# A change to a kernel

A Trainium2 kernel in Tile for eight cores. Each change is traced through the code before it is run; then its result is given, and at the end why.

## The inputs

From the reference program:

~~~python
kernel_name = 'mk_adaln_d1_jaxref_r8_ed7e6e'
~~~

The reference program's inputs, by name, type and shape, before any split over the cores:

~~~text
L0_attn_x: bfloat16 [16, 512, 128]
L0_attn_norm_g: bfloat16 [128]
L0_attn_norm_b: bfloat16 [128]
L0_attn_f_Win: bfloat16 [512, 128]
L0_attn_f_convw: bfloat16 [256, 1, 4]
L0_attn_f_convb: bfloat16 [256]
L0_attn_f_Wx: bfloat16 [40, 256]
L0_attn_f_Wdt: bfloat16 [256, 8]
L0_attn_f_bdt: bfloat16 [256]
L0_attn_f_Alog: bfloat16 [256, 16]
L0_attn_f_D: bfloat16 [256]
L0_attn_f_Wout: bfloat16 [128, 256]
L0_attn_b_Win: bfloat16 [512, 128]
L0_attn_b_convw: bfloat16 [256, 1, 4]
L0_attn_b_convb: bfloat16 [256]
L0_attn_b_Wx: bfloat16 [40, 256]
L0_attn_b_Wdt: bfloat16 [256, 8]
L0_attn_b_bdt: bfloat16 [256]
L0_attn_b_Alog: bfloat16 [256, 16]
L0_attn_b_D: bfloat16 [256]
L0_attn_b_Wout: bfloat16 [128, 256]
L0_ffn_gate_w: bfloat16 [128, 8]
L0_ffn_ew1: bfloat16 [8, 128, 256]
L0_ffn_ew2: bfloat16 [8, 128, 256]
L0_ffn_ew3: bfloat16 [8, 256, 128]
L0_ffn_sw1: bfloat16 [128, 256]
L0_ffn_sw2: bfloat16 [128, 256]
L0_ffn_sw3: bfloat16 [256, 128]
L0_c: bfloat16 [16, 128]
L0_wmod: bfloat16 [128, 768]
~~~

## The kernel

This version passes the check below.

~~~python
import concourse.bass as bass
import concourse.tile as tile
from concourse import mybir
F32 = mybir.dt.float32
BF = mybir.dt.bfloat16
ALU = mybir.AluOpType
ACT = mybir.ActivationFunctionType
ET = mybir.EngineType
PSUM = bass.MemoryType.PSUM
SH = ("core_a", "core_b", "hbm")
DIRS = ("f", "b")
LA = 18
NH = 3
ND = 6
def input_shard_spec():
    return {"L0_attn_x": (SH, None, None), "L0_c": (SH, None)}
def kernel(tc, ins, outs):
    with (
        tc.tile_pool(name="cst", bufs=1) as cst,
        tc.tile_pool(name="wk", bufs=2) as wk,
        tc.tile_pool(name="pb", bufs=3, space=PSUM) as pbp,
        tc.tile_pool(name="py", bufs=2, space=PSUM) as pyp,
        tc.tile_pool(name="pa", bufs=1, space=PSUM) as pap,
        tc.tile_pool(name="pm", bufs=2, space=PSUM) as pmp,
        tc.tile_pool(name="dr", bufs=1, space=bass.MemoryType.DRAM) as drp,
        tc.manual_schedule(engines={ET.Activation, ET.DVE, ET.Pool, ET.PE}),
    ):
        body(tc, ins, outs, cst, wk, pbp, pyp, pap, pmp, drp)
def body(tc, ins, outs, cst, wk, pbp, pyp, pap, pmp, drp):
    nc = tc.nc
    out = outs[0]
    nd = ins["L0_attn_x"]
    V, S, P, PE = nc.vector, nc.scalar, nc.gpsimd, nc.tensor
    def pm(dtype=F32, n=512):
        return pmp.tile([128, n], dtype, name="pm", tag="pm")
    def pb_(dtype=F32, n=512):
        return pbp.tile([128, n], dtype, name="pb", tag="pb")
    xs = [cst.tile([128, 4, 128], BF, name=f"xs{b}") for b in range(2)]
    def load_x(eng, b):
        eng.dma_start(xs[b][:].rearrange("p (c j) d -> p c j d", c=2), nd[b].rearrange("(c p j) d -> p c j d", c=2, p=128))
    cT = cst.tile([128, 2], BF, name="cT")
    nc.sync.dma_start(cT[:], ins["L0_c"][:, :].rearrange("b k -> k b"))
    load_x(nc.sync, 0)
    wmod = cst.tile([128, 768], BF, name="wmod")
    S.dma_start(wmod[:], ins["L0_wmod"][:, :])
    W = {}
    def load_win(eng, z):
        p = f"L0_attn_{z}_"
        w = W[z] = {}
        w["Win"] = cst.tile([128, 4, 128], BF, name=f"Win{z}")
        eng.dma_start(w["Win"][:], ins[p + "Win"][:, :].rearrange("(c e) d -> e c d", e=128))
        sm = w["sm"] = cst.tile([128, 2, 23], BF, name=f"sm{z}")
        eng.dma_start(sm[:, :, 0:4], ins[p + "convw"][:, :, :].rearrange("(h p) o j -> p h (o j)", p=128))
    def load_w(eng, z, skip):
        if not skip:
            load_win(eng, z)
        p = f"L0_attn_{z}_"
        w = W[z]
        sm = w["sm"]
        eng.dma_start(sm[:, :, 4:5], ins[p + "convb"][:].rearrange("(h p o) -> p h o", p=128, o=1))
        w["Wx"] = cst.tile([40, 256], BF, name=f"Wx{z}")
        eng.dma_start(w["Wx"][:], ins[p + "Wx"][:, :])
        w["Wdt"] = cst.tile([128, 2, 8], BF, name=f"Wdt{z}")
        eng.dma_start(w["Wdt"][:], ins[p + "Wdt"][:, :].rearrange("(h p) r -> p h r", p=128))
        eng.dma_start(sm[:, :, 5:6], ins[p + "bdt"][:].rearrange("(h p o) -> p h o", p=128, o=1))
        eng.dma_start(sm[:, :, 6:7], ins[p + "D"][:].rearrange("(h p o) -> p h o", p=128, o=1))
        eng.dma_start(sm[:, :, 7:23], ins[p + "Alog"][:, :].rearrange("(h p) n -> p h n", p=128))
    ngb = cst.tile([128, 2], BF, name="ngb")
    load_w(nc.sync, "f", 0)
    P.dma_start(ngb[:, 0:1], ins["L0_attn_norm_g"][:].rearrange("(p o) -> p o", o=1))
    P.dma_start(ngb[:, 1:2], ins["L0_attn_norm_b"][:].rearrange("(p o) -> p o", o=1))
    load_x(nc.sync, 1)
    ones = cst.tile([128, 4], BF, name="ones")
    V.memset(ones[:], 1.0)
    one32 = cst.tile([128, 1], F32, name="one32")
    V.memset(one32[:], 1.0)
    idb = cst.tile([128, 128], BF, name="idb")
    idf = cst.tile([128, 128], F32, name="idf")
    def diag(o, i, n):
        P.affine_select(
            out=o, in_=i.unsqueeze(2).to_broadcast([128, n, 128]), pattern=[[0, n], [-1, 128]],
            base=0, channel_multiplier=1, compare_op=ALU.is_equal, fill=0.0)
    diag(idb[:].unsqueeze(1), ones[:, 0:1], 1)
    mhalf = cst.tile([128, 8], F32, name="mhalf")
    V.memset(mhalf[:], -0.5)
    ngf = cst.tile([128, 2], F32, name="ngf")
    xnT = [cst.tile([128, 518], BF, name=f"xnT{b}") for b in range(2)]
    for b in range(2):
        P.memset(xnT[b][:, 0:3], 0.0)
        P.memset(xnT[b][:, 515:518], 0.0)
    one_r = cst.tile([1, 128], BF, name="one_r")
    V.memset(one_r[:], 1.0)
    inc_r = cst.tile([1, 384], BF, name="inc_r")
    V.memset(inc_r[:], 0.0)
    V.memset(inc_r[:, 128:256], 1.0)
    sc = cst.tile([128, 2], F32, name="sc")
    S.activation(sc[:], mhalf[:, 0:2], ACT.Silu)
    S.activation(sc[:], cT[:], ACT.Silu)
    load_win(S, "b")
    load_w(nc.sync, "b", 1)
    s2 = cst.tile([128, 2, 2], BF, name="s2")
    scb = [cst.tile([128, 2, 128], BF, name=f"scb{b}") for b in range(2)]
    mod = cst.tile([128, 2, 768], F32, name="mod")
    def mod_s():
        V.tensor_copy(s2[:, 0], sc[:])
        V.tensor_tensor(out=s2[:, 1], in0=sc[:], in1=s2[:, 0], op=ALU.subtract)
        for b in range(2):
            V.tensor_copy(scb[b][:], s2[:, :, b].unsqueeze(2).to_broadcast([128, 2, 128]))
    def mod_mm(b, q, pool=pm):
        ps = pool()
        PE.matmul(ps[:, 0:384], lhsT=one_r[:], rhs=inc_r[:], start=True, stop=False)
        for i in range(2):
            PE.matmul(ps[:, 0:384], lhsT=scb[b][:, i, :], rhs=wmod[:, q * 384:(q + 1) * 384], start=False, stop=(i == 1))
        S.activation(mod[:, b, q * 384:(q + 1) * 384], ps[:, 0:384], ACT.Copy)
    def M(b, i):
        return mod[:, b, i * 128:(i + 1) * 128]
    def bc4(b, i):
        return M(b, i).unsqueeze(1).to_broadcast([128, 4, 128])
    def gates():
        g = mod[:].rearrange("p b (i d) -> p b i d", i=6)[:, :, 2::3, :]
        sg = wk.tile([128, 2, 2, 128], F32, name="sg", bufs=1)
        ng = wk.tile([128, 2, 2, 128], F32, name="ng", bufs=1)
        V.tensor_scalar(out=sg[:], in0=g, scalar1=0.0, scalar2=2.0, op0=ALU.is_ge, op1=ALU.mult)
        V.tensor_scalar(out=ng[:], in0=g, scalar1=-1.0, scalar2=0.25, op0=ALU.mult, op1=ALU.max)
        V.tensor_tensor(out=ng[:], in0=ng[:], in1=g, op=ALU.max)
        V.scalar_tensor_tensor(out=g, in0=sg[:], scalar=-1.0, in1=ng[:], op0=ALU.add, op1=ALU.mult)
    def stats(src, nj=4):
        st = wk.tile([128, 4, 6], F32, name="st")
        mv = wk.tile([128, 4, 2], F32, name="mv")
        rs = wk.tile([128, 4], F32, name="rs")
        for j in range(nj):
            V.bn_stats(out=st[:, j, :], in_=src[:, j, :])
        for j in range(nj):
            V.bn_aggr(out=mv[:, j, :], in_=st[:, j, :])
        V.tensor_scalar_add(rs[:, 0:nj], mv[:, 0:nj, 1], 1e-5)
        P.tensor_tensor(out=rs[:, 0:nj], in0=rs[:, 0:nj], in1=mhalf[:, 0:nj], op=ALU.pow)
        return mv, rs
    def apply(dst, src, b, isc, ish, mv, rs, nj=4):
        for j in range(nj):
            V.scalar_tensor_tensor(out=dst[:, j, :], in0=src[:, j, :], scalar=mv[:, j, 0:1], in1=M(b, isc), op0=ALU.subtract, op1=ALU.mult)
        for j in range(nj):
            V.scalar_tensor_tensor(out=dst[:, j, :], in0=dst[:, j, :], scalar=rs[:, j:j + 1], in1=M(b, ish), op0=ALU.mult, op1=ALU.add)
    xg = [cst.tile([128, 4, 128], F32, name=f"xg{b}") for b in range(2)]
    hs = {}
    sts = {}
    def norm1s(b):
        sts[b] = stats(xs[b])
    def norm1a(b):
        h = hs[b] = wk.tile([128, 4, 128], F32, name="h")
        apply(h, xs[b], b, 1, 0, *sts[b])
        sts[b] = stats(h)
    def norm2a(b):
        h = hs[b]
        xh = wk.tile([128, 4, 128], BF, name="xh", bufs=1)
        mv, rs = sts[b]
        for j in range(4):
            V.tensor_scalar(out=xh[:, j, :], in0=h[:, j, :], scalar1=mv[:, j, 0:1], scalar2=rs[:, j:j + 1], op0=ALU.subtract, op1=ALU.mult)
        sts[b, 0] = xh
    def norm2t(b):
        ps = sts[b, 1] = pm(BF)
        for j in range(4):
            PE.transpose(ps[:, j * 128:(j + 1) * 128], sts[b, 0][:, j, :], idb[:])
    def norm2b(b):
        S.activation(
            xnT[b][:, 3:515].rearrange("d (c p j) -> d c j p", c=2, j=2),
            sts[b, 1][:].rearrange("d (c j p) -> d c j p", c=2, j=2), ACT.Identity, scale=ngf[:, 0:1], bias=ngf[:, 1:2])
    def norm_x(b):
        P.tensor_tensor(out=xg[b][:], in0=hs[b][:], in1=bc4(b, 2), op=ALU.mult)
        P.tensor_tensor(out=xg[b][:], in0=xg[b][:], in1=xs[b][:], op=ALU.add)
    def prep_s(z):
        smf = W[z]["smf"] = cst.tile([128, 2, 23], F32, name=f"smf{z}")
        V.tensor_copy(smf[:, :, 0:5], W[z]["sm"][:, :, 0:5])
    def prep_s2(z):
        V.tensor_copy(W[z]["smf"][:, :, 5:23], W[z]["sm"][:, :, 5:23])
    def prep_d(z):
        w = W[z]
        for hf in range(2):
            dw = w["dw", hf] = wk.tile([128, 4, 128], BF, name="dw")
            diag(dw[:], w["smf"][:, hf, 0:4], 4)
    def prep_w(z):
        w = W[z]
        WT = w["WT"] = cst.tile([128, 2, 4, 128], BF, name=f"WT{z}")
        for hf in range(2):
            ps = pb_()
            for j in range(4):
                PE.matmul(ps[:, j * 128:(j + 1) * 128], lhsT=w["Win"][:, hf, :], rhs=w["dw", hf][:, j, :], start=True, stop=True)
            S.activation(WT[:, hf], ps[:].rearrange("p (j e) -> p j e", j=4), ACT.Copy)
    def prep_x(z):
        w = W[z]
        ps = pm(BF)
        for hf in range(2):
            PE.transpose(ps[:, hf * 40:(hf + 1) * 40], w["Wx"][:, hf * 128:(hf + 1) * 128], idb[0:40, 0:40])
        for hf in range(2):
            PE.transpose(ps[0:8, 128 + hf * 128:256 + hf * 128], w["Wdt"][:, hf, :], idb[:])
        WxT = w["WxT"] = cst.tile([128, 2, 40], BF, name=f"WxT{z}")
        WdT = w["WdT"] = cst.tile([8, 256], BF, name=f"WdT{z}")
        S.activation(WxT[:].rearrange("p h r -> p (h r)"), ps[:, 0:80], ACT.Copy)
        S.activation(WdT[:], ps[0:8, 128:384], ACT.Copy)
        ps = pm(BF)
        for hf in range(2):
            PE.transpose(ps[:, hf * 128:(hf + 1) * 128], w["Win"][:, 2 + hf, :], idb[:])
        WzT = w["WzT"] = cst.tile([128, 256], BF, name=f"WzT{z}")
        S.activation(WzT[:], ps[:, 0:256], ACT.Copy)
    def prep_D(z):
        dD = W[z]["dD"] = cst.tile([128, 2, 128], BF, name=f"dD{z}")
        diag(dD[:], W[z]["smf"][:, :, 6], 2)
    def prep_wout(z):
        w = W[z]
        Wout = cst.tile([128, 256], BF, name=f"Wout{z}")
        nc.sync.dma_start(Wout[:], ins[f"L0_attn_{z}_Wout"][:, :])
        ps = pm(BF)
        for hf in range(2):
            PE.transpose(ps[:, hf * 128:(hf + 1) * 128], Wout[:, hf * 128:(hf + 1) * 128], idb[:])
        WoT = cst.tile([128, 256], BF, name=f"WoT{z}")
        S.activation(WoT[:], ps[:, 0:256], ACT.Copy)
        w["WoG"] = [cst.tile([128, 2, 128], BF, name=f"WoG{z}{b}") for b in range(2)]
        for b in range(2):
            P.tensor_tensor(out=w["WoG"][b][:], in0=WoT[:].rearrange("p (h d) -> p h d", h=2),
                            in1=M(b, 2).unsqueeze(1).to_broadcast([128, 2, 128]), op=ALU.mult)
    u = [[cst.tile([128, 2, 512], BF, name=f"u{b}{zi}") for zi in range(2)] for b in range(2)]
    zs = [[cst.tile([128, 2, 512], BF, name=f"zs{b}{zi}") for zi in range(2)] for b in range(2)]
    def in_u(b, zi, hf, pool=pm):
        w = W[DIRS[zi]]
        ps = pool()
        for j in range(4):
            s = j if zi == 0 else 6 - j
            PE.matmul(ps[:], lhsT=w["WT"][:, hf, j, :], rhs=xnT[b][:, s:s + 512], start=(j == 0), stop=(j == 3))
        S.activation(u[b][zi][:, hf], ps[:], ACT.Silu, bias=w["smf"][:, hf, 4:5])
    def in_z(b, zi, hf, pool=pm):
        w = W[DIRS[zi]]
        ps = pool()
        PE.matmul(ps[:], lhsT=w["WzT"][:, hf * 128:(hf + 1) * 128], rhs=xnT[b][:, 3:515], start=True, stop=True)
        S.activation(zs[b][zi][:, hf], ps[:], ACT.Silu)
    dts = {}
    Bg = {}
    Cg = {}
    Cbt = {}
    xds = {}
    A = [cst.tile([128, 2, 16], F32, name=f"A{zi}") for zi in range(2)]
    cdr = drp.tile([2, 2, 16, 512], BF, name="cdr")
    def xproj(b, zi):
        w = W[DIRS[zi]]
        uu = u[b][zi]
        ps = pm()
        for hf in range(2):
            PE.matmul(ps[0:40, :], lhsT=w["WxT"][:, hf, :], rhs=uu[:, hf, :], start=(hf == 0), stop=(hf == 1))
        xds[b, zi, 1] = ps
        ps = xds[b, zi, 2] = pm()
        for tt in range(4):
            for hf in range(2):
                PE.matmul(ps[:, tt * 32:(tt + 1) * 32], lhsT=uu[:, hf, tt * 128:(tt + 1) * 128],
                          rhs=w["WxT"][:, hf, 8:40], start=(hf == 0), stop=(hf == 1))
    def xproj_e(b, zi):
        xd = xds[b, zi] = wk.tile([40, 512], BF, name="xd")
        V.tensor_copy(xd[:], xds[b, zi, 1][0:40, :])
        nc.sync.dma_start(cdr[zi, b], xd[24:40, :])
        ps = xds[b, zi, 2]
        pv = ps[:, 0:128].rearrange("p (t n) -> p t n", t=4)
        bg = Bg[b, zi] = wk.tile([128, 4, 4, 4], BF, name="Bg")
        V.tensor_copy(bg[:].rearrange("p g t n -> p t g n"), pv[:, :, 0:16].rearrange("p t (g n) -> p t g n", g=4))
        cg = Cg[b, zi] = wk.tile([128, 4, 4], BF, name="Cg")
        if cpath(b, zi, 0):
            V.tensor_copy(cg[:], pv[:, :, 16::4])
    def cpath(b, zi, g):
        return b == 1
    def load_C(b, zi, g):
        Cb = Cbt[b, zi, g] = cst.tile([128, 4, 512], BF, name="Cb", tag="Cb", bufs=4)
        f = 1 if cpath(b, zi, g) else 0
        nc.sync.dma_start(Cb[:, f:4], cdr[zi, b, 4 * g + f:4 * g + 4].unsqueeze(0).to_broadcast([128, 4 - f, 512]))
    def dtproj(b, zi, hf):
        w = W[DIRS[zi]]
        if hf == 0:
            dts[b, zi] = cst.tile([128, 2, 512], F32, name="dt", tag="dt", bufs=3)
        ps = pm()
        PE.matmul(ps[:], lhsT=w["WdT"][:, hf * 128:(hf + 1) * 128], rhs=xds[b, zi][0:8, :], start=True, stop=True)
        S.activation(dts[b, zi][:, hf], ps[:], ACT.Softplus, bias=w["smf"][:, hf, 5:6])
    dgt = {}
    duT = {}
    pys = {}
    a_t = {}
    b_t = {}
    hh_t = {}
    units = []
    for b in range(2):
        units += [(b, 0, 0, 0, 512), (b, 0, 1, 0, 512)]
        units += [(b, 1, hf, lo, lo + 256) for lo in (256, 0) for hf in range(2)]
    NK = 16 * len(units)
    T = []
    for k in range(NK):
        T.append(0.0 if k == 0 else T[-1] + (units[(k - 1) // 16][4] - units[(k - 1) // 16][3]) / 512)
    kp = [[cst.tile([128, 16], F32, name=f"kp{b}{hf}") for hf in range(2)] for b in range(2)]
    zdr = drp.tile([5, 128, 128, 16], BF, name="zdr")
    def zero_diag():
        zt = cst.tile([128, 128, 16], BF, name="dgt", tag="dgt", bufs=ND)
        V.memset(zt[:], 0.0)
        for g in range(5):
            nc.sync.dma_start(zdr[g], zt[:])
    def diag_bc(b, zi, g):
        t = cst.tile([128, 128, 16], BF, name="dgt", tag="dgt", bufs=ND)
        src = (Bg[b, zi][:, g] if g < 4 else Cg[b, zi][:]).rearrange("p t n -> p (t n)")
        if (b, zi) == (0, 0):
            tv = t[:].rearrange("p e r -> p (e r)").rearrange("p (r e) -> p r e", r=16)
            diag(tv, src, 16)
            dgt[b, zi, g] = lambda tt, q, tv=tv: tv[:, tt * 4 + q, :]
        else:
            dgt[b, zi, g] = lambda tt, q, t=t: t[:, :, tt * 4 + q]
            base = zdr[g]
            dd = bass.AP(tensor=base.tensor, offset=base.offset, ap=[[129 * 16, 128], [1, 16]])
            nc.sync.dma_start(dd, src)
            nc.sync.dma_start(t[:], zdr[g])
    def prep_unit(b, zi, hf):
        du = duT[b, zi, hf, 0] = wk.tile([128, 512], BF, name="du", bufs=1)
        (V if (b, zi, hf) == (0, 0, 0) else P).tensor_tensor(out=du[:], in0=dts[b, zi][:, hf], in1=u[b][zi][:, hf], op=ALU.mult)
    def prep_unit_t(b, zi, hf):
        du = duT[b, zi, hf, 0]
        ps = pm(BF)
        for tt in range(4):
            PE.transpose(ps[:, tt * 128:(tt + 1) * 128], du[:, tt * 128:(tt + 1) * 128], idb[:])
        t = duT[b, zi, hf] = wk.tile([128, 512], BF, name="duT")
        S.activation(t[:], ps[:], ACT.Copy)
    def loc(k):
        ui, n = divmod(k, 16)
        b, zi, hf, lo, hi = units[ui]
        return ui, n, b, zi, hf, lo, hi, n // 4, n % 4
    def tile_of(k):
        ui, n = divmod(k, 16)
        half = units[ui][4] - units[ui][3] == 256
        return (ui, n // 2 if half else n), half
    def emit_a(k):
        ui, n, b, zi, hf, lo, hi, g, q = loc(k)
        (_, i), half = tile_of(k)
        if not half or n % 2 == 0:
            t = cst.tile([128, 512], BF, name="a", tag="a", bufs=LA + 2)
            a_t["t"] = t
        v = a_t["t"][:, (n % 2) * 256:(n % 2) * 256 + 256] if half else a_t["t"][:]
        a_t[k] = v
        S.activation(v, dts[b, zi][:, hf, lo:hi], ACT.Exp, scale=A[zi][:, hf, n:n + 1])
    def pb_mm(k):
        ui, n, b, zi, hf, lo, hi, g, q = loc(k)
        pb = b_t[k] = pb_()
        for tt in range(lo // 128, hi // 128):
            PE.matmul(pb[:, tt * 128 - lo:(tt + 1) * 128 - lo], lhsT=duT[b, zi, hf][:, tt * 128:(tt + 1) * 128], rhs=dgt[b, zi, g](tt, q), start=True, stop=True)
    def scan(k):
        ui, n, b, zi, hf, lo, hi, g, q = loc(k)
        w = hi - lo
        if q == 0:
            hh_t[ui, g, 0] = wk.tile([128, 512], BF, name="hq")
            dst = hh_t[ui, g, 0][:, :w]
        else:
            if q == 1:
                hh_t[ui, g] = wk.tile([128, 3, 512], BF, name="hh", bufs=NH)
            dst = hh_t[ui, g][:, q - 1, :w]
        a, pb = a_t[k], b_t[k][:, :w]
        if zi == 0:
            V.tensor_tensor_scan(out=dst, data0=a, data1=pb, initial=0.0, op0=ALU.mult, op1=ALU.add)
        else:
            ini = 0.0 if hi == 512 else kp[b][hf][:, n:n + 1]
            V.tensor_tensor_scan(out=dst[:, ::-1], data0=a[:, ::-1], data1=pb[:, ::-1], initial=ini, op0=ALU.mult, op1=ALU.add)
    def carry(k):
        ui, n, b, zi, hf, lo, hi, g, q = loc(k)
        if zi == 1 and lo == 256:
            if q == 0:
                P.tensor_copy(kp[b][hf][:, n:n + 1], hh_t[ui, g, 0][:, 0:1])
            elif q == 3:
                P.tensor_copy(kp[b][hf][:, n - 2:n + 1], hh_t[ui, g][:, :, 0])
    def c_trans(k):
        ui, n, b, zi, hf, lo, hi, g, q = loc(k)
        w = hi - lo
        if n == 0:
            pys[ui] = pyp.tile([128, 512], F32, name="py")
            PE.matmul(pys[ui][:, :w], lhsT=W[DIRS[zi]]["dD"][:, hf, :], rhs=u[b][zi][:, hf, lo:hi], start=True, stop=False, skip_group_check=True)
        hqT = hh_t[ui, g, 1] = wk.tile([128, 512], BF, name="hqT")
        if not cpath(b, zi, g):
            P.tensor_tensor(out=hqT[:, :w], in0=hh_t[ui, g, 0][:, :w], in1=Cbt[b, zi, g][:, 0, lo:hi], op=ALU.mult)
            return
        ps = pm(BF)
        for tt in range(w // 128):
            PE.transpose(ps[:, tt * 128:(tt + 1) * 128], hh_t[ui, g, 0][:, tt * 128:(tt + 1) * 128], idb[:])
        S.activation(hqT[:, :w], ps[:, :w], ACT.Copy)
    def c_mm(k):
        ui, n, b, zi, hf, lo, hi, g, q = loc(k)
        w = hi - lo
        hqT = hh_t[ui, g, 1]
        if not cpath(b, zi, g):
            PE.matmul(pys[ui][:, :w], lhsT=idb[:], rhs=hqT[:, :w], start=False, stop=False, skip_group_check=True)
            return
        for tt in range(w // 128):
            PE.matmul(pys[ui][:, tt * 128:(tt + 1) * 128], lhsT=hqT[:, tt * 128:(tt + 1) * 128], rhs=dgt[b, zi, 4](lo // 128 + tt, g), start=False, stop=False, skip_group_check=True)
    def h_c(k):
        ui, n, b, zi, hf, lo, hi, g, q = loc(k)
        w = hi - lo
        hc = hh_t[ui, g, 2] = wk.tile([128, 3, 512], BF, name="hc")
        eng = V if k == NK - 1 else P
        eng.tensor_tensor(out=hc[:, :, :w], in0=hh_t[ui, g][:, :, :w], in1=Cbt[b, zi, g][:, 1:4, lo:hi], op=ALU.mult)
    def n_sum(k):
        ui, n, b, zi, hf, lo, hi, g, q = loc(k)
        w = hi - lo
        for i in range(3):
            PE.matmul(pys[ui][:, :w], lhsT=idb[:], rhs=hh_t[ui, g, 2][:, i, :w], start=False, stop=(g == 3 and i == 2), skip_group_check=True)
    def fin_unit(ui):
        b, zi, hf, lo, hi = units[ui]
        V.tensor_tensor(out=zs[b][zi][:, hf, lo:hi], in0=zs[b][zi][:, hf, lo:hi], in1=pys[ui][:, :hi - lo], op=ALU.mult)
    acc_bf = [cst.tile([128, 4, 128], BF, name=f"acc{b}") for b in range(2)]
    gw = cst.tile([128, 8], BF, name="gw")
    w1 = cst.tile([128, 9, 256], BF, name="w1")
    w2 = cst.tile([128, 9, 256], BF, name="w2")
    w3 = cst.tile([128, 9, 2, 128], BF, name="w3")
    EX = (8, 0, 1, 2, 3, 4, 5, 6, 7)
    def load_moe():
        e = nc.sync
        e.dma_start(gw[:], ins["L0_ffn_gate_w"][:, :])
        e.dma_start(w1[:, 8, :], ins["L0_ffn_sw1"][:, :])
        e.dma_start(w2[:, 8, :], ins["L0_ffn_sw2"][:, :])
        e.dma_start(w3[:, 8, :, :], ins["L0_ffn_sw3"][:, :].rearrange("(k h) d -> h k d", h=128))
        e.dma_start(w1[:, 0:8, :], ins["L0_ffn_ew1"][:, :, :].rearrange("e d h -> d e h"))
        e.dma_start(w2[:, 0:8, :], ins["L0_ffn_ew2"][:, :, :].rearrange("e d h -> d e h"))
        for kk in range(2):
            e.dma_start(w3[:, 0:8, kk, :], ins["L0_ffn_ew3"][:, kk * 128:(kk + 1) * 128, :].rearrange("e h d -> h e d"))
    class Post:
        def __init__(self, b, c):
            self.b, self.c = b, c
            self.sl, self.x2 = {}, {}
        def bc(self, i, n=2):
            return M(self.b, i).unsqueeze(1).to_broadcast([128, n, 128])
        def outproj(self):
            b, c = self.b, self.c
            ps = self.ps = pm()
            for j in range(2):
                for zi, z in enumerate(DIRS):
                    for hf in range(2):
                        PE.matmul(ps[:, j * 128:(j + 1) * 128], lhsT=zs[b][zi][:, hf, c * 256 + j:(c + 1) * 256:2], rhs=W[z]["WoG"][b][:, hf, :],
                                  start=(zi == 0 and hf == 0), stop=(zi == 1 and hf == 1))
        def add_x1(self):
            x1 = self.x1 = xg[self.b][:, 2 * self.c:2 * self.c + 2]
            V.tensor_tensor(out=x1, in0=x1, in1=self.ps[:, 0:256].rearrange("p (j d) -> p j d", j=2), op=ALU.add)
            self.st = stats(x1, 2)
        def norm(self):
            h2 = self.h2 = wk.tile([128, 2, 128], F32, name="h2", bufs=1)
            apply(h2, self.x1, self.b, 4, 3, *self.st, nj=2)
            self.h2b = wk.tile([128, 2, 128], BF, name="h2b")
            P.tensor_copy(self.h2b[:], h2[:])
        def trans(self):
            ps = self.ps = pm()
            for j in range(2):
                PE.transpose(ps[:, j * 128:(j + 1) * 128], self.h2[:, j, :], idf[:])
        def evac(self):
            self.hT = wk.tile([128, 256], BF, name="hT")
            S.activation(self.hT[:], self.ps[:, 0:256], ACT.Copy)
        def low(self):
            self.lT = wk.tile([128, 256], BF, name="lT", bufs=1)
            V.tensor_tensor(out=self.lT[:], in0=self.ps[:, 0:256], in1=self.hT[:], op=ALU.subtract)
        def logits(self):
            ps = self.ps2 = pm()
            for j in range(2):
                PE.matmul(ps[:, j * 8:(j + 1) * 8], lhsT=self.hT[:, j * 128:(j + 1) * 128], rhs=gw[:], start=True, stop=False)
                PE.matmul(ps[:, j * 8:(j + 1) * 8], lhsT=self.lT[:, j * 128:(j + 1) * 128], rhs=gw[:], start=False, stop=True)
        def gate_a(self):
            lg = self.lg = wk.tile([128, 2, 8], F32, name="lg", bufs=1)
            V.tensor_copy(lg[:].rearrange("p j e -> p (j e)"), self.ps2[:, 0:16])
            mx = self.mx = wk.tile([128, 2, 8], F32, name="mx", bufs=1)
            for j in range(2):
                V.max(out=mx[:, j, :], in_=lg[:, j, :])
            th = self.th = wk.tile([128, 2], F32, name="th", bufs=1)
            V.tensor_tensor(out=th[:], in0=mx[:, :, 0], in1=mx[:, :, 1], op=ALU.subtract)
            S.activation(th[:], th[:], ACT.Tanh, scale=0.5)
        def gate_b(self):
            lg, mx, th = self.lg, self.mx, self.th
            wg = self.wg = wk.tile([128, 2, 8], F32, name="wg")
            p2 = wk.tile([128, 2], F32, name="p2", bufs=1)
            m1 = wk.tile([128, 2, 8], F32, name="m1", bufs=1)
            m2 = wk.tile([128, 2, 8], F32, name="m2", bufs=1)
            b8 = lambda t: t.unsqueeze(2).to_broadcast([128, 2, 8])
            V.tensor_tensor(out=m1[:], in0=lg[:], in1=b8(mx[:, :, 0]), op=ALU.is_ge)
            V.tensor_tensor(out=m2[:], in0=lg[:], in1=b8(mx[:, :, 1]), op=ALU.is_ge)
            V.tensor_scalar(out=p2[:], in0=th[:], scalar1=-0.5, scalar2=0.5, op0=ALU.mult, op1=ALU.add)
            V.tensor_tensor(out=m1[:], in0=m1[:], in1=b8(th[:]), op=ALU.mult)
            V.tensor_tensor(out=m2[:], in0=m2[:], in1=b8(p2[:]), op=ALU.mult)
            V.tensor_tensor(out=wg[:], in0=m1[:], in1=m2[:], op=ALU.add)
            self.dg = {}
            self.xsT = wk.tile([128, 8, 256], BF, name="xsT", bufs=1)
        def route_d(self, j):
            dg = self.dg[j] = wk.tile([128, 8, 128], BF, name="dgw")
            diag(dg[:], self.wg[:, j, :], 8)
        def route(self, j, e4, pool, eng):
            ps = pool()
            for e in range(4):
                PE.matmul(ps[:, e * 128:(e + 1) * 128], lhsT=self.h2b[:, j, :], rhs=self.dg[j][:, e4 * 4 + e, :], start=True, stop=True)
            o, i = self.xsT[:, e4 * 4:e4 * 4 + 4, j * 128:(j + 1) * 128], ps[:].rearrange("p (e t) -> p e t", e=4)
            if eng is V:
                V.tensor_copy(o, i)
            else:
                S.activation(o, i, ACT.Copy)
        def ex_1(self, e, pool, dst=None):
            ps = pool()
            for hf in range(2):
                PE.matmul(ps[:, hf * 256:(hf + 1) * 256], lhsT=w1[:, e, hf * 128:(hf + 1) * 128], rhs=self.hT[:], start=True, stop=True)
            self.sl[e] = wk.tile([128, 512], BF, name="sl", bufs=3)[:] if dst is None else dst
            S.activation(self.sl[e], ps[:], ACT.Silu)
        def ex_2(self, e, pool, evac):
            ps = pool()
            for hf in range(2):
                PE.matmul(ps[:, hf * 256:(hf + 1) * 256], lhsT=w2[:, e, hf * 128:(hf + 1) * 128],
                          rhs=self.hT[:] if e == 8 else self.xsT[:, e], start=True, stop=True)
            self.x2[e] = ps[:]
            if evac:
                self.x2[e] = wk.tile([128, 512], BF, name="x2")[:]
                S.activation(self.x2[e], ps[:], ACT.Copy)
        def ex_p(self, e):
            V.tensor_tensor(out=self.sl[e], in0=self.sl[e], in1=self.x2[e], op=ALU.mult)
        def ex_3(self, e):
            if e == 8:
                self.acc = pap.tile([128, 512], F32, name="pa")
            for hf in range(2):
                for j in range(2):
                    PE.matmul(self.acc[:, j * 128:(j + 1) * 128], lhsT=self.sl[e][:, hf * 256 + j * 128:hf * 256 + (j + 1) * 128], rhs=w3[:, e, hf, :],
                              start=(e == 8 and j == 0 and hf == 0), stop=(e == 7 and hf == 1), skip_group_check=True)
        def finish(self):
            o1 = wk.tile([128, 2, 128], F32, name="o1", bufs=1)
            V.tensor_tensor(out=o1[:], in0=self.bc(5), in1=self.acc[:, 0:256].rearrange("p (j d) -> p j d", j=2), op=ALU.mult)
            V.tensor_tensor(out=acc_bf[self.b][:, 2 * self.c:2 * self.c + 2], in0=o1[:], in1=self.x1, op=ALU.add)
        def gather(self):
            b, c = self.b, self.c
            every = cst.tile([128, 8, 256], BF, name="dgt", tag="dgt", bufs=ND)
            with tc.collective(replica_groups=[list(range(8))], shared_outs=[every[:]], sems=1) as cc:
                (recv,) = cc.sems
                cc.remote_dma_broadcast_einops(every[:], acc_bf[b][:, 2 * c:2 * c + 2].rearrange("p j d -> p (j d)"), remote_sem=recv, repeat="R p f -> S p R f")
                cc.wait_inc(recv, 16, acquire=[every[:]])
            nc.sync.dma_start(
                out=out[:, :, :].rearrange("(r b) (c p j) d -> b c p r (j d)", b=2, c=2, p=128)[b, c], in_=every[:])
    mod_s()
    norm1s(0)
    mod_mm(0, 0, pb_)
    prep_s("f")
    prep_d("f")
    prep_x("f")
    norm1a(0)
    prep_w("f")
    V.tensor_copy(ngf[:], ngb[:])
    prep_s2("f")
    S.activation(A[0][:], W["f"]["smf"][:, :, 7:23], ACT.Exp)
    S.activation(sc[:], sc[:], ACT.Silu)
    norm2a(0)
    norm2t(0)
    norm2b(0)
    in_u(0, 0, 0, pb_)
    in_u(0, 0, 1, pb_)
    V.tensor_scalar(out=A[0][:], in0=A[0][:], scalar1=-1.0, scalar2=None, op0=ALU.mult)
    prep_s("b")
    prep_s2("b")
    norm1s(1)
    prep_D("f")
    prep_d("b")
    mod_mm(1, 0)
    norm1a(1)
    xproj(0, 0)
    xproj_e(0, 0)
    for g in range(4):
        load_C(0, 0, g)
    prep_w("b")
    diag_bc(0, 0, 0)
    norm2a(1)
    dtproj(0, 0, 0)
    dtproj(0, 0, 1)
    prep_unit(0, 0, 0)
    prep_unit_t(0, 0, 0)
    norm2t(1)
    norm2b(1)
    diag_bc(0, 0, 1)
    prep_D("b")
    side = {}
    hold = []
    def kat(k, f, *a):
        side.setdefault(min(k, NK + 11), []).append(lambda: f(*a))
    def at(t, f, *a):
        k = next((i for i in range(NK) if T[i] >= t - 1e-6), NK + int(2 * (t - 128)))
        kat(k, f, *a)
    def hat(t, f, *a):
        at(t, f, *a)
        hold.append((t, t + 0.99))
    def A_b():
        S.activation(A[1][:], W["b"]["smf"][:, :, 7:23], ACT.Exp)
    def A_bn():
        V.tensor_scalar(out=A[1][:], in0=A[1][:], scalar1=-1.0, scalar2=None, op0=ALU.mult)
    def pa_():
        return pap.tile([128, 512], F32, name="pa")
    at(0, zero_diag)
    at(2, load_moe)
    at(3, diag_bc, 0, 0, 2)
    at(5, prep_x, "b")
    at(6, mod_mm, 0, 1)
    at(7, diag_bc, 0, 0, 3)
    at(7, mod_mm, 1, 1)
    at(8, A_b)
    at(10, A_bn)
    hat(9, in_u, 0, 1, 0)
    hat(10, in_u, 0, 1, 1, pa_)
    hat(10, in_z, 0, 0, 0)
    hat(11, in_u, 1, 0, 0)
    hat(11, in_z, 0, 0, 1, pa_)
    hat(12, in_u, 1, 0, 1)
    hat(13, in_u, 1, 1, 0, pa_)
    hat(14, in_u, 1, 1, 1)
    at(13, xproj, 0, 1)
    at(14, xproj_e, 0, 1)
    at(15, xproj, 1, 0)
    at(16, xproj_e, 1, 0)
    hat(17, dtproj, 0, 1, 0)
    hat(17, dtproj, 0, 1, 1)
    hat(18, dtproj, 1, 0, 0)
    hat(18, dtproj, 1, 0, 1)
    at(24, gates)
    at(27, prep_wout, "f")
    at(28, norm_x, 0)
    at(29, prep_wout, "b")
    at(30, norm_x, 1)
    at(31, lambda: diag(idf[:].unsqueeze(1), one32[:, 0:1], 1))
    for i, (b, zi, hf) in enumerate([(0, 1, 0), (0, 1, 1), (1, 0, 0), (1, 0, 1), (1, 1, 0), (1, 1, 1)]):
        hat(36 + i // 2, in_z, b, zi, hf)
    at(44, xproj, 1, 1)
    at(45, xproj_e, 1, 1)
    hat(52, dtproj, 1, 1, 0)
    hat(52, dtproj, 1, 1, 1)
    for t, (b, zi, hf) in ((10, (0, 0, 1)), (26, (0, 1, 0)), (33, (0, 1, 1)), (58, (1, 0, 0)), (69, (1, 0, 1)), (88, (1, 1, 0)), (97, (1, 1, 1))):
        at(t, prep_unit, b, zi, hf)
        at(t + 2, prep_unit_t, b, zi, hf)
    for (b, zi), ts in (((0, 1), (20, 24, 28, 32)), ((1, 0), (52, 58, 60, 62)), ((1, 1), (83, 88, 92, 96))):
        for g in range(4):
            at(ts[g], load_C, b, zi, g)
            at(ts[g], diag_bc, b, zi, g)
            if g == 0 and cpath(b, zi, 0):
                at(ts[0] + 1, diag_bc, b, zi, 4)
    def post(b, c, t, d, te, de):
        p = Post(b, c)
        for dt_, f in ((0, p.outproj), (1, p.add_x1), (3.5, p.norm), (5, p.trans), (5.5, p.evac), (6.5, p.low), (7, p.logits), (8.5, p.gate_a), (10, p.gate_b)):
            at(t + d * dt_, f)
        for j in range(2):
            at(t + d * (10.5 + j), p.route_d, j)
            for e4 in range(2):
                at(t + d * (13.5 + 1.5 * j + e4), p.route, j, e4, pm, S)
        for i, e in enumerate(EX):
            at(te + de * i, p.ex_1, e, pm)
            at(te + de * i, p.ex_2, e, pm, True)
            at(te + de * i + 2, p.ex_p, e)
            at(te + de * i + 3, p.ex_3, e)
        hold.append((te, te + 9 * de))
        at(te + de * 8 + 5, p.finish)
        at(te + de * 8 + 6, p.gather)
    post(0, 1, 53, 1, 70, 0.9)
    post(0, 0, 69, 1, 88, 0.9)
    p1 = Post(1, 1)
    t = 116.5
    for dt_, f in ((0, p1.outproj), (1, p1.add_x1), (3.5, p1.norm), (5, p1.trans), (5.5, p1.evac), (6.5, p1.low), (7, p1.logits), (8.5, p1.gate_a), (10, p1.gate_b)):
        at(t + dt_, f)
    for j in range(2):
        at(t + 10.5, p1.route_d, j)
    ka = 0
    tiles = {}
    for k in range(NK):
        tiles.setdefault(tile_of(k)[0], len(tiles))
    def tid(k):
        return tiles[tile_of(k)[0]]
    def emit(lim):
        nonlocal ka
        if ka < NK and tid(ka) <= lim:
            emit_a(ka)
            ka += 1
    for _ in range(3):
        emit(99)
    pb_mm(0)
    pb_mm(1)
    def K(t):
        return next((i for i in range(NK) if T[i] >= t - 1e-6), NK + int(2 * (t - 128)))
    nsum_at = {}
    for ui, (b, zi, hf, lo, hi) in enumerate(units):
        full = hi - lo == 512
        for k in range(16 * ui + 3, 16 * ui + 16, 4):
            nsum_at.setdefault(K(T[k] + (6 if full else 3.5)), []).append(k)
        if ui < len(units) - 1:
            kat(K(T[16 * ui + 15] + (8 if full else 4.5)), fin_unit, ui)
    for k in range(NK + 12):
        if k < NK and not any(h <= T[k] < h2 for h, h2 in hold):
            for _ in range(2):
                emit(tid(k) + LA)
        if k + 2 < NK:
            pb_mm(k + 2)
        if k < NK:
            scan(k)
            carry(k)
            if k % 4 == 3:
                h_c(k)
        if k >= 1 and (k - 1) % 4 == 0 and k - 1 < NK:
            c_trans(k - 1)
        if k >= 4 and (k - 4) % 4 == 0 and k - 4 < NK:
            c_mm(k - 4)
        for kk in nsum_at.get(k, ()):
            if kk < NK - 8:
                n_sum(kk)
        for f in side.get(k, ()):
            f()
        if k == NK:
            n_sum(NK - 5)
            n_sum(NK - 1)
            break
    done = NK
    p0 = Post(1, 0)
    def rest(lo_, hi_):
        for k in range(lo_, hi_):
            for f in side.get(k, ()):
                f()
    rest(NK + 1, NK + 12)
    fin_unit(len(units) - 1)
    p0.outproj()
    p0.add_x1()
    def py_():
        return pyp.tile([128, 512], F32, name="py")
    def sl_tile():
        return cst.tile([128, 512], BF, name="a", tag="a", bufs=LA + 2)[:]
    def finish_experts(p, pool1):
        for i in range(len(EX) + 2):
            if i < len(EX):
                p.ex_2(EX[i], pm if i % 2 else py_, i % 2 == 0)
            if 1 <= i <= len(EX):
                p.ex_p(EX[i - 1])
            if i >= 2:
                p.ex_3(EX[i - 2])
    for e in EX:
        p1.ex_1(e, pb_, sl_tile())
    for j in range(2):
        p1.route(j, 0, pm, S)
        p1.route(j, 1, pm, V)
    p0.norm()
    finish_experts(p1, pb_)
    p0.trans()
    p0.evac()
    p0.low()
    p1.finish()
    p1.gather()
    p0.logits()
    p0.gate_a()
    p0.gate_b()
    for j in range(2):
        p0.route_d(j)
    for e in EX:
        p0.ex_1(e, pb_, sl_tile())
    for j in range(2):
        p0.route(j, 0, pm, S)
        p0.route(j, 1, pm, V)
    finish_experts(p0, pb_)
    p0.finish()
    p0.gather()
~~~

## The check

Each version is built for the chip and then run in the instruction-level simulator with its race detector on. The run must end, and the outputs must be finite and agree with the reference within bounds. A version can fail by a data race, a semaphore race, a deadlock, NaN or inf, wrong values, a read of memory that it has not written, or a refusal by the build. The simulator fills memory that was never written with NaN and refuses most reads of bytes that still belong to an earlier tile. Tile gives a tile its slot at its first write; tiles of one tag take their slots in the order in which the code first writes them, while other ready work may be reordered; a deadlock over slots is found when the kernel is built.

## Change 1, to the kernel above

~~~diff
--- before.py
+++ after.py
@@ -12,6 +12,7 @@
 LA = 18
 NH = 3
 ND = 6
+CH = ()
 def input_shard_spec():
     return {"L0_attn_x": (SH, None, None), "L0_c": (SH, None)}
 def kernel(tc, ins, outs):
@@ -283,7 +284,10 @@
     units = []
     for b in range(2):
         units += [(b, 0, 0, 0, 512), (b, 0, 1, 0, 512)]
-        units += [(b, 1, hf, lo, lo + 256) for lo in (256, 0) for hf in range(2)]
+        if b in CH:
+            units += [(b, 1, hf, lo, lo + 256) for lo in (256, 0) for hf in range(2)]
+        else:
+            units += [(b, 1, 0, 0, 512), (b, 1, 1, 0, 512)]
     NK = 16 * len(units)
     T = []
     for k in range(NK):
@@ -358,7 +362,7 @@
             V.tensor_tensor_scan(out=dst[:, ::-1], data0=a[:, ::-1], data1=pb[:, ::-1], initial=ini, op0=ALU.mult, op1=ALU.add)
     def carry(k):
         ui, n, b, zi, hf, lo, hi, g, q = loc(k)
-        if zi == 1 and lo == 256:
+        if lo == 256:
             if q == 0:
                 P.tensor_copy(kp[b][hf][:, n:n + 1], hh_t[ui, g, 0][:, 0:1])
             elif q == 3:
@@ -477,7 +481,7 @@
             V.tensor_tensor(out=m2[:], in0=m2[:], in1=b8(p2[:]), op=ALU.mult)
             V.tensor_tensor(out=wg[:], in0=m1[:], in1=m2[:], op=ALU.add)
             self.dg = {}
-            self.xsT = wk.tile([128, 8, 256], BF, name="xsT", bufs=1)
+            self.xsT = wk.tile([128, 8, 256], BF, name="xsT", bufs=2)
         def route_d(self, j):
             dg = self.dg[j] = wk.tile([128, 8, 128], BF, name="dgw")
             diag(dg[:], self.wg[:, j, :], 8)
@@ -507,9 +511,9 @@
                 S.activation(self.x2[e], ps[:], ACT.Copy)
         def ex_p(self, e):
             V.tensor_tensor(out=self.sl[e], in0=self.sl[e], in1=self.x2[e], op=ALU.mult)
-        def ex_3(self, e):
+        def ex_3(self, e, pool=None):
             if e == 8:
-                self.acc = pap.tile([128, 512], F32, name="pa")
+                self.acc = (pool or pa_)()
             for hf in range(2):
                 for j in range(2):
                     PE.matmul(self.acc[:, j * 128:(j + 1) * 128], lhsT=self.sl[e][:, hf * 256 + j * 128:hf * 256 + (j + 1) * 128], rhs=w3[:, e, hf, :],
@@ -620,10 +624,10 @@
     at(45, xproj_e, 1, 1)
     hat(52, dtproj, 1, 1, 0)
     hat(52, dtproj, 1, 1, 1)
-    for t, (b, zi, hf) in ((10, (0, 0, 1)), (26, (0, 1, 0)), (33, (0, 1, 1)), (58, (1, 0, 0)), (69, (1, 0, 1)), (88, (1, 1, 0)), (97, (1, 1, 1))):
+    for t, (b, zi, hf) in ((10, (0, 0, 1)), (26, (0, 1, 0)), (42, (0, 1, 1)), (58, (1, 0, 0)), (74, (1, 0, 1)), (90, (1, 1, 0)), (106, (1, 1, 1))):
         at(t, prep_unit, b, zi, hf)
         at(t + 2, prep_unit_t, b, zi, hf)
-    for (b, zi), ts in (((0, 1), (20, 24, 28, 32)), ((1, 0), (52, 58, 60, 62)), ((1, 1), (83, 88, 92, 96))):
+    for (b, zi), ts in (((0, 1), (20, 24, 28, 32)), ((1, 0), (52, 56, 60, 64)), ((1, 1), (84, 88, 92, 96))):
         for g in range(4):
             at(ts[g], load_C, b, zi, g)
             at(ts[g], diag_bc, b, zi, g)
@@ -645,14 +649,8 @@
         hold.append((te, te + 9 * de))
         at(te + de * 8 + 5, p.finish)
         at(te + de * 8 + 6, p.gather)
-    post(0, 1, 53, 1, 70, 0.9)
-    post(0, 0, 69, 1, 88, 0.9)
-    p1 = Post(1, 1)
-    t = 116.5
-    for dt_, f in ((0, p1.outproj), (1, p1.add_x1), (3.5, p1.norm), (5, p1.trans), (5.5, p1.evac), (6.5, p1.low), (7, p1.logits), (8.5, p1.gate_a), (10, p1.gate_b)):
-        at(t + dt_, f)
-    for j in range(2):
-        at(t + 10.5, p1.route_d, j)
+    post(0, 1, 74, 1, 91, 0.9)
+    post(0, 0, 80, 1, 107, 0.9)
     ka = 0
     tiles = {}
     for k in range(NK):
@@ -701,50 +699,72 @@
             n_sum(NK - 5)
             n_sum(NK - 1)
             break
-    done = NK
-    p0 = Post(1, 0)
-    def rest(lo_, hi_):
-        for k in range(lo_, hi_):
-            for f in side.get(k, ()):
-                f()
-    rest(NK + 1, NK + 12)
-    fin_unit(len(units) - 1)
-    p0.outproj()
-    p0.add_x1()
     def py_():
         return pyp.tile([128, 512], F32, name="py")
     def sl_tile():
         return cst.tile([128, 512], BF, name="a", tag="a", bufs=LA + 2)[:]
-    def finish_experts(p, pool1):
-        for i in range(len(EX) + 2):
-            if i < len(EX):
-                p.ex_2(EX[i], pm if i % 2 else py_, i % 2 == 0)
-            if 1 <= i <= len(EX):
-                p.ex_p(EX[i - 1])
-            if i >= 2:
-                p.ex_3(EX[i - 2])
-    for e in EX:
-        p1.ex_1(e, pb_, sl_tile())
+    for k in range(NK + 1, NK + 12):
+        for f in side.get(k, ()):
+            f()
+    fin_unit(len(units) - 1)
+    X, Y = Post(1, 0), Post(1, 1)
+    X.outproj()
+    X.add_x1()
+    Y.outproj()
+    Y.add_x1()
+    X.norm()
+    X.trans()
+    X.evac()
+    Y.norm()
+    X.low()
+    Y.trans()
+    Y.evac()
+    X.ex_1(8, pb_, sl_tile())
+    X.logits()
+    X.gate_a()
+    Y.low()
+    Y.logits()
+    X.ex_1(0, pb_, sl_tile())
+    X.ex_1(1, pb_, sl_tile())
+    X.gate_b()
+    X.route_d(0)
+    X.route_d(1)
+    Y.gate_a()
+    X.ex_2(8, py_, False)
+    X.ex_p(8)
+    Y.ex_1(8, pb_, sl_tile())
+    X.ex_1(2, pb_, sl_tile())
+    Y.gate_b()
+    X.ex_3(8)
+    Y.ex_2(8, py_, False)
+    Y.ex_p(8)
     for j in range(2):
-        p1.route(j, 0, pm, S)
-        p1.route(j, 1, pm, V)
-    p0.norm()
-    finish_experts(p1, pb_)
-    p0.trans()
-    p0.evac()
-    p0.low()
-    p1.finish()
-    p1.gather()
-    p0.logits()
-    p0.gate_a()
-    p0.gate_b()
+        X.route(j, 0, pm, S)
+        X.route(j, 1, pm, V)
     for j in range(2):
-        p0.route_d(j)
-    for e in EX:
-        p0.ex_1(e, pb_, sl_tile())
-    for j in range(2):
-        p0.route(j, 0, pm, S)
-        p0.route(j, 1, pm, V)
-    finish_experts(p0, pb_)
-    p0.finish()
-    p0.gather()
+        Y.route_d(j)
+    first = [(X, 3), (X, 4), (X, 5), (X, 6), (X, 7)] + [(Y, e) for e in range(8)]
+    second = [(X, e) for e in range(8)] + [(Y, e) for e in range(8)]
+    def emit_first():
+        if first:
+            p, e = first.pop(0)
+            p.ex_1(e, pb_, sl_tile())
+    Y.ex_3(8, py_)
+    for i in range(len(second) + 2):
+        if i < len(second):
+            p, e = second[i]
+            p.ex_2(e, pm, False)
+        emit_first()
+        if 1 <= i <= len(second):
+            p, e = second[i - 1]
+            p.ex_p(e)
+        if i >= 2:
+            p, e = second[i - 2]
+            p.ex_3(e)
+            if e == 7:
+                p.finish()
+                p.gather()
+        if i in (2, 4):
+            j = i // 2 - 1
+            Y.route(j, 0, py_, S)
+            Y.route(j, 1, py_, S)
~~~

### Trace

1. Hunks in order. `CH = ()` and `units`: the backward direction becomes two 512-wide units per `b`. `carry`: the test becomes `lo == 256`. `xsT`: 2 slots instead of 1. `ex_3`: optional `pool` for `acc`. The times of `prep_unit`, `load_C` and `diag_bc` move. Posts for `b=0` move to 74 and 80, and Post(1,1) leaves the main loop. The tail is rewritten: X and Y interleave, Y's accumulator sits in tag `py`, and Y's routes also use `py`.

2. Units. With `CH` empty there are 8 units of 16, so NK=128 and T[k]=k. Is `kp` read without being written? `ini = 0.0 if hi == 512 else kp...` always takes 0.0, and `carry` never fires, since `lo` is always 0. `kp` is neither written nor read; an untouched tile takes no slot, and `Cg` for b=0 is also allocated and never touched. The reversed scan covers all 512 columns from zero, which is what the chained halves computed.

3. Unit plumbing. `pb_mm` fills tt 0..3, one 2 KiB bank. `pb` holds k, k+1, k+2 in 3 slots. `c_mm` uses `lo // 128 + tt`, that is 0..3. `pys[ui]` is first written at 16ui+1, `n_sum` ends at 16ui+21 and `fin_unit` runs at 16ui+23; unit ui+2 starts at 16ui+33, so two `py` slots suffice. For the last unit, kk=115 runs at 121 and 119 at 125, then 123 and 127 at k=128. `c_mm(124)` also runs at 128, before the stop matmul. Nothing is dropped or doubled.

4. Lookahead of `a`. Holds at 91–99 and 107–115 stop `emit`. Around k=90 `ka` is 109; by 106 it is 123; at 116, 117 and 118 it goes 125, 127, 128. It stays above k. A new tile at k+18 needs the slot of k−2, whose scan is coded earlier. `dts[1,1]` at 52 precedes a(96).

5. Moved prep. `duT` (2 slots): (0,1,1) is written at 44 and needed by pb_mm(48) at 46, with the old (0,0,1) last read at 29. (1,0,1) is written at 76, needed at 78, old reader 61. (1,1,1) is written at 108, needed at 110, old reader 93. At k=44, does `prep_unit_t` deadlock behind `xproj(1,1)`, whose two `pm` tiles are read only at 45? The list runs xproj first, so the transpose waits for `xproj_e` on the Vector engine. That needs scan(45), whose pb_mm(45) was queued at 43, ahead of the waiting transpose. There is a stall but no cycle.

6. `Cb` (4 slots): reload at 52 follows h_c(51), 56 follows 55, 60 follows 59, 64 follows 63; 84–96 follow 83–95. `dgt` (6 slots): at 88 the live tiles are old cg, g2, g3 and new g0, cg, plus the new g1, six in all. At 92 old g2 ended at 89; at 96 old g3 ended at 93, and cg's `c_mm(92)` is coded before the side work. `every` at 105 is the sixth tile. They fit.

7. The two overlapping posts. A: norm 78, trans 79, evac 80, low and logits 81, gate_a 83, gate_b 84, routes 88–90, experts from 91. B: outproj 80, add_x1 81, norm 84, trans 85, low 87, gate_a 89, gate_b 90, routes 94–96, experts from 107. The single-slot `h2`, `lT`, `lg`, `mx` and `th` of A are read out before B writes them. At k=81, `c_trans(80)` wants a `pm` slot while A.trans and B.outproj hold both. A.low and B.add_x1 on the Vector engine free them, and neither needs a PE instruction at or after that transpose. No cycle. At 89 `c_trans` meets B's logits, which B.gate_a frees without later PE work; the same conclusion.

8. `xsT`: A writes 88–90 and reads to 99; B writes from 94. Two slots cover this, and X and Y reuse them after 99 and 115. `hT`: A 80–99, B 86–115, two slots. `dgw`: A's are read by 90, B's start at 91. `pa`: A 94–104, B 110–120. `sl` (3 slots): at 94 `ex_3` of the first expert is listed before `ex_1` of the fourth. `x2`: at 93 `ex_p` precedes the third `ex_2`. Space: cst about 140.6 KB, wk with the extra 4096 bytes about 58.9 KB, total near 199.5 KB against about 208 KiB.

9. Tail up to the loop. Y.norm rewrites `h2` after X.trans and X's copy. Y.low rewrites `lT` after X.logits. Y.gate_a rewrites `lg`, `mx`, `th` after X.gate_b. `pm` runs X.outproj, Y.outproj, X.trans, Y.trans, X.logits, Y.logits; each slot's last reader is coded before the tile two later. Y.route_d follows X.route, so `dgw` has room. `pa_` is bound in `body` before any `ex_3` call.

10. Y's accumulator in `py`. X.ex_2(8) and Y.ex_2(8) take two `py` tiles, both read by `ex_p` before `Y.ex_3(8, py_)`. That accumulator then keeps one slot to the end. Do four Y.route tiles get stuck? Slots come from a free pool, not a fixed rotation, so each route takes the other slot, freed by the ScalarE copy of the route before. Different banks also protect the accumulation: the Trainium skill's PSUM page says a starting matmul clears written-bits over its own 2 KiB bank only. In the accumulator's bank only (e=8, j=0, hf=0) starts; j=1 then overwrites cleared bits.

11. Loop. i=0: ex_2(X,0), ex_1(X,3). i=1: ex_2(X,1), ex_1(X,4), ex_p(X,0). i=2: ex_2(X,2), needing the slot that ex_p(X,0) freed. ex_1(X,3) at 0 precedes its ex_p at 4. Y.route runs at 2 and 4, before ex_2(Y,0) at 8. ex_1(Y,0) at 5 precedes ex_p at 9; ex_1(Y,7) at 12 precedes 16. X finishes at i=9, Y at i=17. The `sl` tiles number 18 in 20 slots of `a`.

12. Operands: `ex_p` and `finish` each read one PSUM and one SBUF tensor. Routes on `py` go through ScalarE. GpSimd touches no PSUM.

13. Weighing. No fault was found. The riskiest new access is `self.acc = (pool or pa_)()` holding a `py` slot while Y's routes pass through the other; it is closed by the free-pool allocation and by `S.activation(o, i, ACT.Copy)` releasing each route tile. A small doubt remains over that slot choice. The forecast is that the version passes.

Verdict before the run: it passes the check (chance of passing: 83 in 100).

### Result

The version passed the check.

## Why change 1 passed

A near version deadlocked:

~~~text
concourse.bass_interp.DeadlockException: Deadlock detected!
Tile xsT_1953 (needed by I-2064, InstActivation from kernel.py::496) is waiting for a slot of tag 'xsT' (without tag= or offset=, a tile's tag is its name) of pool 'wk' (bufs=1); all of that tag's slots are held by xsT_1799.
Tile pm_2083 (needed by I-2084, InstMatmult from kernel.py::506) is waiting for a slot of tag 'pm' (without tag= or offset=, a tile's tag is its name) of pool 'pm' (bufs=2); all of that tag's slots are held by pm_2059, pm_2078.
If the tiles on a line above must be live at the same time, raise bufs= for their tag or give some of them another tag.
[cut]
~~~

From that version to this one:

~~~diff
--- before.py
+++ after.py
@@ -482,5 +482,5 @@
             V.tensor_tensor(out=wg[:], in0=m1[:], in1=m2[:], op=ALU.add)
             self.dg = {}
-            self.xsT = wk.tile([128, 8, 256], BF, name="xsT", bufs=1)
+            self.xsT = wk.tile([128, 8, 256], BF, name="xsT", bufs=2)
         def route_d(self, j):
             dg = self.dg[j] = wk.tile([128, 8, 128], BF, name="dgw")
~~~

The change brings the two `b=0` posts close together. `post(0, 1, 74, 1, 91, 0.9)` fills its `xsT` at 88–90 and reads it in `ex_2` until 99. `post(0, 0, 80, 1, 107, 0.9)` writes its own `xsT` from 94, so two of these tiles are live at once. `name="xsT", bufs=2` provides for that.

With `bufs=1` the message shows two waits of the cycle. `xsT_1953`, needed by the InstActivation I-2064, waits for `xsT_1799`. Line 496, counted from the diff's line numbers, is `S.activation(o, i, ACT.Copy)` in `route`, so by the times above this is the second post's first route copy, waiting for the first post's tile. That tile is freed only after the first post's last `ex_2`. The next `ex_2` matmul, I-2084, needs `pm_2083`, while `pm_2059` (likely the route tile) and `pm_2078` (likely an `ex_1` tile) hold both slots. Both are emptied on the Activation queue, at or behind I-2064, and the code puts that engine under `manual_schedule`.

The rule comes from the message and the slot rule under "The check": a tile gets its slot at its first write and needs a free one. The older kernel lived with one slot because its posts read and wrote `xsT` in turn: `post(0, 1, 53, 1, 70, 0.9)` ended its reads near 78, and the next routes began near 83.

On a chip. No chip run of this version is shown, and a pass in the simulator leaves that open.

The trace in hindsight. The forecast was right. Step 8 decided it: "A writes 88–90 and reads to 99; B writes from 94. Two slots cover this", which recounts correctly, and the near version's deadlock with one slot confirms it. Step 13 ranked the `py` accumulator as the riskiest access; the pass settles that doubt for the build and simulator, along with the stalls weighed in steps 5 and 7. The free-pool premise of steps 10 and 13 rests on Tile's allocator, which the printed kernel does not show. Recounted, no step's conclusion is false. Step 12's operand count fits the tail's `ex_p` and the first instruction of `finish`; the posts' `ex_p` (with `evac` true) and the second instruction of `finish` read two SBUF tensors.

To carry over. When retiming makes two instances of a staged routine overlap, compare each single-slot tile's last read with the next instance's first write. An engine kept in code order that blocks on that write can also hold back the evacuations which the earlier reads need.
